# A change to a kernel

A Trainium2 kernel in raw Bass. Each change is traced through the code before it is run; then its result is given, and at the end why.

## The inputs

The reference program's inputs, by name, type and shape:

~~~text
x: float32 [64, 128, 256]
adj: int32 [64, 128, 128]
L0_gnn_Wq: float32 [256, 256]
L0_gnn_bq: float32 [256]
L0_gnn_Wk: float32 [256, 256]
L0_gnn_bk: float32 [256]
L0_gnn_Wv: float32 [256, 256]
L0_gnn_bv: float32 [256]
L0_gnn_Wo: float32 [256, 256]
L0_gnn_bo: float32 [256]
L0_gnn_gamma: float32 [256]
L0_gnn_beta: float32 [256]
L1_gnn_Wq: float32 [256, 256]
L1_gnn_bq: float32 [256]
L1_gnn_Wk: float32 [256, 256]
L1_gnn_bk: float32 [256]
L1_gnn_Wv: float32 [256, 256]
L1_gnn_bv: float32 [256]
L1_gnn_gamma: float32 [256]
L1_gnn_beta: float32 [256]
~~~

## The kernel

This version passes the check below. Parts that the changes do not touch are left out, as marked.

~~~python
from contextlib import ExitStack
import numpy as np
import concourse.bass as bass
from concourse import mybir
FP32 = mybir.dt.float32
F32R = mybir.dt.float32r
I32 = mybir.dt.int32
ALU = mybir.AluOpType
ACT = mybir.ActivationFunctionType
B, N, D, H = 64, 128, 256, 8
HD = D // H
G = 4
C = D // 128
T = 2 * N
PAIRS = B // 2
NUM_HOP = 4
ALPHA = 0.1
LN_EPS = 1e-05
SCALE = 1.0 / float(np.sqrt(HD))
MASKED = -1.0e30
BIG = 3.0e38
class Pair:
    def __init__(self, number):
        self.number = number
    def __add__(self, d):
        return Pair(self.number + d)
    def __sub__(self, d):
        return Pair(self.number - d)
    @property
    def parity(self):
        return self.number % 2
    @property
    def real(self):
        return 0 <= self.number < PAIRS
    @property
    def last_two(self):
        return PAIRS - 2 <= self.number < PAIRS
    def is_(self, number):
        return self.number == number
class Count:
    def __init__(self, sem, per):
        self.sem, self.per = sem, per
    def at(self, pair, j=None):
        j = self.per if j is None else j
        return max(0, self.per * pair.number + j)
class DmaCount:
# ... lines 47 to 55 stand in the diff
        def sb(name, shape, dt=FP32):
            return ctx.enter_context(nc.sbuf_tensor(name, shape, dt))
        def bank(name, n=1):
            return ctx.enter_context(nc.psum_tensor(name, [128, 512 * n], FP32))
        def count(name, per=1):
            return Count(ctx.enter_context(nc.semaphore(name)), per)
        def sem(name):
            return ctx.enter_context(nc.semaphore(name))
        def over_bc(name):
            return [[[count(f"{name}{l}_{b}{c}") for c in range(C)] for b in range(2)] for l in range(2)]
        def over_j(name):
            return [count(f"{name}{j}") for j in range(NUM_HOP)]
        P0, P1 = Pair(0), Pair(1)
        Q, R = Pair(PAIRS - 2), Pair(PAIRS - 1)
        NW = 7
        w_raw = [sb(f"w_raw{i}", [128, C, D]) for i in range(4, NW)]
        w_hi = sb("w_hi", [128, NW, C, D], F32R)
        w_lo = sb("w_lo", [128, NW, C, D], F32R)
        NR, NC = 6, 7
        BO0, GA0, BE0, BV1, GA1, BE1 = range(NR)
        BQ0c, BK0c, BQ1c, BK1c, BV0c, BE0c, GA0c = range(NC)
        row = sb("row", [128, NR, D])
# ... lines 78 to 80 left out
        bo_row = sb("bo_row", [128, 1, D])
        r_row = sb("r_row", [128, 1, D])
        b1_col = sb("b1_col", [128, 2, C])
        ident = sb("ident", [128, 128])
        mhalf = sb("mhalf", [128, 2])
        xt_in = [sb(f"xt_in{i}", [128, C, T]) for i in range(2)]
        x_in = [sb(f"x_in{i}", [128, 2, D]) for i in range(2)]
        adj_in = [sb(f"adj_in{i}", [128, 2, N], I32) for i in range(2)]
        mask = [sb(f"mask{i}", [128, 2, N]) for i in range(2)]
        def raw(i):
            if i < 4:
                return pT1[1][:, i // 2, 4 * (i % 2):4 * (i % 2) + 4, :].rearrange("p (c o) n -> p c (o n)", c=C)
# ... lines 93 to 97 left out
        sm = [sb(f"sm{l}", [128, 2, H, N]) for l in range(2)]
        nmax = [sb(f"nmax{l}", [128, 2, H]) for l in range(2)]
        ex = [sb(f"ex{l}", [128, 2, H, N]) for l in range(2)]
        tot = [sb(f"tot{l}", [128, 2, H]) for l in range(2)]
        rec = [sb(f"rec{l}", [128, 2, H]) for l in range(2)]
        pr = [sb(f"pr{l}", [128, 2, H, N]) for l in range(2)]
        v0 = sb("v0", [128, 2, D])
        v1 = [sb("v1", [128, 2, D]), w_raw[1]]
        v = [[v0, v0], v1]
        z0s = [sb("z0s", [128, 2, D]), w_raw[0]]
        pT0 = sb("pT0", [128, 2, H, N])
        pT1 = [sb(f"pT1_{i}", [128, 2, H, N]) for i in range(2)]
        pT = [[pT0, pT0], pT1]
        bst = [sb(f"bst{l}", [128, 2, 6]) for l in range(2)]
        mv = [sb(f"mv{l}", [128, 2, 2]) for l in range(2)]
        ve = [sb(f"ve{l}", [128, 2]) for l in range(2)]
        rstd = [sb(f"rstd{l}", [128, 2]) for l in range(2)]
        oh = sb("oh", [128, 2 * C, N], F32R)
        ol = sb("ol", [128, 2 * C, N], F32R)
        xb = sb("xb", [128, 2, D])
        y0 = sb("y0", [128, 2, D])
        xn = [sb(f"xn{i}", [128, 2, D]) for i in range(2)]
        zf = [sb(f"zf{i}", [128, 2, D]) for i in range(4)]
# ... lines 121 to 127 stand in the diff
        ps_k = [F[2], F[1]]
        ps_v = [F[0], F[2]]
        ps_T = [[[F[3], F[3]], [F[2], F[1]]],
                [[F[0], F[3]], [F[1], F[3]]]]
        ps_av, ps_wo, ps_x1 = F[1], F[1], F[1]
# ... lines 133 to 135 left out
        qr = [count(f"q{l}_ready", 2) for l in range(2)]
        kr = [count(f"k{l}_ready", 2) for l in range(2)]
        vr = [count(f"v{l}_ready", 2) for l in range(2)]
        sr = [count(f"s{l}_ready") for l in range(2)]
# ... lines 140 to 143 left out
        hr = over_j("hopT_ready")
        zr = over_j("hop_ready")
        q_s = [count(f"q{l}_saved") for l in range(2)]
        exps = [[count(f"exp{l}_{b}_done", 4) for b in range(2)] for l in range(2)]
        oh_s = count("oh_saved")
        x1h_s = count("x1h_saved")
        hT_s = over_j("hopT_saved")
        k_s = [count(f"k{l}_saved") for l in range(2)]
        v_s = [count(f"v{l}_saved") for l in range(2)]
        mx = over_bc("masked")
        rec_s = [[count(f"rec{l}_{b}_done") for b in range(2)] for l in range(2)]
# ... lines 155 to 160 left out
        bn_s = [count(f"bn{l}_done") for l in range(2)]
        ag_s = [count(f"aggr{l}_done") for l in range(2)]
        ve_s = [count(f"var_eps{l}_done") for l in range(2)]
        xn_s = [count(f"xn{b}_done") for b in range(2)]
        on_s = [count(f"out{b}_normed") for b in range(2)]
        z_s = over_j("hop_saved")
        pT_s = over_bc("pT_saved")
        xb_s = count("xb_done")
        pr_s = [[count(f"probs{l}_{b}_done") for b in range(2)] for l in range(2)]
        rstd_s = [count(f"rstd{l}_done") for l in range(2)]
        z0_s = count("z0s_done")
        xg_s = count("xn_scaled")
        xr_s = count("residual_done")
        zf_s = count("zf_done")
        og_s = count("out_scaled")
        o_s = count("out_done")
# ... lines 177 to 183 stand in the diff
        id_in = sem("ident_in")
        wh_s = sem("w_hi_done")
        wl_s = sem("w_lo_done")
        bq_s = sem("bq0s_done")
        sc_s = sem("spread_col_done")
        mh_s = sem("mhalf_done")
        fold_r = sem("folds_ready")
        rr_s = sem("r_row_begun")
# ... lines 192 to 197 stand in the diff
            return W_ORDER.index(i) + 1
        def run(step, begin, end):
            for t in range(begin, end):
                step(Pair(t))
        def both(r):
            return r.broadcast_to([128, 2, D])
# ... lines 204 to 206 left out
        def _(sp):
            def load_xt(p):
                if p.real:
                    sp.wait_ge(xl_s.sem, xl_s.at(p - 2))
                    sp.dma_start(xt_in[p.parity][:, :, :], x_t[bass.ds(p.number, 1)].rearrange("a p c t -> (a p) c t")
                                 ).then_inc(xt_s.sem(p), 16)
            def load_adj(p):
                if p.real:
                    sp.wait_ge(mask_s.sem, mask_s.at(p - 2))
                    sp.dma_start(adj_in[p.parity][:, :, :], adj[bass.ds(p.number * 2, 2)].rearrange("b n m -> n b m")
                                 ).then_inc(adj_s.sem(p), 16)
            def load_x(p):
                if p.real:
                    sp.wait_ge(xb_s.sem, xb_s.at(p - 2))
                    sp.dma_start(x_in[p.parity][:, :, :], x[bass.ds(p.number * 2, 2)].rearrange("b n d -> n b d")
                                 ).then_inc(x_s.sem(p), 16)
            def load_w(i):
                sp.dma_start(raw(i), w[i].rearrange("(c p) o -> p c o", p=128)).then_inc(w_in[i], 16)
            def store(p):
# ... lines 226 to 235 stand in the diff
            load_w(W_ORDER[1])
            sp.dma_start(col[:, :, :], cols).then_inc(col_in, 16)
            load_adj(P0)
            load_w(W_ORDER[2])
            sp.dma_start(ident[:, :], ident_d).then_inc(id_in, 16)
# ... lines 241 to 244 left out
            sp.dma_start(row[:, :, :], rows.partition_broadcast(128)).then_inc(row_in, 16)
            load_w(4)
            load_w(5)
            load_w(6)
            def step(t):
                load_xt(t + 2)
                store(t - 9)
# ... lines 252 to 257 stand in the diff
        def _(pe):
            parts = ((0, 0), (0, 1), (1, 0))
            def free(*after):
                for saved, p in after:
                    if p.real:
                        pe.wait_ge(saved.sem, saved.at(p))
                        return
            def weight(p, i):
                if p.is_(0):
                    pe.wait_ge(wh_s, turn(i))
                    pe.wait_ge(wl_s, turn(i))
            def project_T(l, i, c, dst, done):
                x_p, w_p = (xh[l], xl[l]), (w_hi, w_lo)
                for n, (a, e) in enumerate(parts):
                    for kc in range(C):
                        last = nc.tensor.matmul(dst[:, c * T:(c + 1) * T], w_p[e][:, i, kc, c * 128:(c + 1) * 128],
                                                x_p[a][:, kc, :], start=(n == 0 and kc == 0),
                                                stop=(n == 2 and kc == C - 1))
                last.then_inc(done.sem, 1)
            def project(x_p, b, i, dst, done):
                w_p = (w_hi, w_lo)
                for n, (a, e) in enumerate(parts):
                    for kc in range(C):
                        last = nc.tensor.matmul(dst[:, b * D:(b + 1) * D], x_p[a](kc), w_p[e][:, i, kc, :],
                                                start=(n == 0 and kc == 0), stop=(n == 2 and kc == C - 1))
                last.then_inc(done.sem, 1)
# ... lines 284 to 306 left out
            def scores(l, p):
                if p.real:
                    pe.wait_ge(q_s[l].sem, q_s[l].at(p))
                    pe.wait_ge(k_s[l].sem, k_s[l].at(p))
                    for b in range(2):
                        for c in range(C):
                            for g in range(G):
                                r = slice(32 * g, 32 * g + 32)
                                o = 512 * g + (b * C + c) * N
                                last = nc.tensor.matmul(psS[:, o:o + N], qT[l][r, c, b * N:(b + 1) * N],
                                                        kT[l][r, c, b * N:(b + 1) * N], start=True, stop=True)
                    last.then_inc(sr[l].sem, 1)
            def turn_probs(l, b, c, p):
                if p.real:
# ... lines 321 to 323 left out
                    for g in range(G):
                        last = nc.tensor.transpose(ps_T[l][b][c][:, g * N:(g + 1) * N], pr[l][:, b, G * c + g, :],
                                                   ident[:, :])
                    last.then_inc(tr[l][b][c].sem, 1)
            def spread(p_T, dst, src, done):
                for b in range(2):
                    for c in range(C):
                        for g in range(G):
                            h = G * c + g
                            o = b * D + c * N
                            last = nc.tensor.matmul(dst[32 * g:32 * g + 32, o:o + N], src[:, b, h * HD:(h + 1) * HD],
                                                    p_T[:, b, h, :], start=True, stop=True)
                last.then_inc(done.sem, 1)
            def attend(p):
                if p.real:
                    pe.wait_ge(v_s[0].sem, v_s[0].at(p))
                    for saved in pT_s[0][0] + pT_s[0][1]:
                        pe.wait_ge(saved.sem, saved.at(p))
# ... lines 342 to 348 left out
            def turn_x1(p):
                if p.real:
                    for b in range(2):
                        pe.wait_ge(xn_s[b].sem, xn_s[b].at(p))
                    for kc in range(C):
                        for b in range(2):
                            o = kc * T + b * N
                            last = nc.tensor.transpose(ps_x1[:, o:o + N], xn[p.parity][:, b, kc * 128:(kc + 1) * 128],
                                                       ident[:, :])
                    last.then_inc(x1r.sem, 1)
            def hop(j, p):
                if p.real:
                    if j:
                        pe.wait_ge(z_s[j - 1].sem, z_s[j - 1].at(p))
                    else:
                        pe.wait_ge(v_s[1].sem, v_s[1].at(p))
                        for saved in pT_s[1][0] + pT_s[1][1]:
                            pe.wait_ge(saved.sem, saved.at(p))
                    spread(pT1[p.parity], ps_h[j], z[p.parity] if j else v1[p.parity], hr[j])
            def turn_hop(j, p):
                if p.real:
                    pe.wait_ge(hT_s[j].sem, hT_s[j].at(p))
                    for b in range(2):
                        for c in range(C):
# ... lines 373 to 378 stand in the diff
                    pe.wait_ge(w_in[i], 16)
                    for kc in range(C):
                        last = nc.tensor.matmul((ps_fold_bo, ps_fold)[n][:, :D], spread_col[:, n, kc, :],
                                                raw(i)[:, kc, :], start=(kc == 0), stop=(kc == C - 1))
                    last.then_inc(fold_r, 1)
                for n, i in ((0, 4), (1, 5)):
                    pe.wait_ge(w_in[i], 16)
                    for c in range(C):
                        o = D + n * C + c
                        for kc in range(C):
                            last = nc.tensor.matmul(ps_fold[:, o:o + 1], raw(i)[:, kc, c * 128:(c + 1) * 128],
                                                    col[:, BE0c, kc:kc + 1], start=(kc == 0), stop=(kc == C - 1))
                last.then_inc(fold_r, 1)
            def begin():
# ... lines 393 to 401 left out
                free((v_s[0], Pair(0)))
# ... lines 403 to 646 left out
            def end():
# ... lines 648 to 814 left out
                hop(1, Pair(29))
# ... lines 816 to 819 left out
                free((hT_s[1], Pair(29)))
                turn_hop(3, Pair(28))
                free((hT_s[3], Pair(28)))
                values(1, 0, Pair(31))
                free((z_s[2], Pair(28)))
                turn_hop(1, Pair(29))
                free((z_s[3], Pair(28)))
                turn_probs(1, 0, 1, Pair(30))
                values(1, 1, Pair(31))
                free((z_s[1], Pair(29)))
# ... lines 830 to 832 left out
                free((v_s[1], Pair(31)))
                hop(2, Pair(29))
                free((pT_s[1][0][0], Pair(30)))
                hop(0, Pair(30))
                free((hT_s[2], Pair(29)))
                turn_hop(0, Pair(30))
                free((hT_s[0], Pair(30)))
                turn_hop(2, Pair(29))
                free((pT_s[1][1][1], Pair(30)))
                hop(1, Pair(30))
                free((z_s[0], Pair(30)))
                hop(3, Pair(29))
                free((z_s[2], Pair(29)))
                turn_hop(1, Pair(30))
                free((hT_s[1], Pair(30)))
                turn_probs(1, 0, 1, Pair(31))
                free((z_s[1], Pair(30)))
                turn_probs(1, 0, 0, Pair(31))
                free((pT_s[1][1][0], Pair(30)))
                turn_probs(1, 1, 0, Pair(31))
                free((pT_s[1][0][1], Pair(31)))
                turn_probs(1, 1, 1, Pair(31))
                free((hT_s[3], Pair(29)))
# ... lines 856 to 883 stand in the diff
        @block.scalar
        def _(act):
            def round_w(i):
                act.wait_ge(w_in[i], 16)
                if i < 4:
                    nc.scalar.activation(w_hi[:, i, :, :], raw(i), ACT.Copy).then_inc(wh_s, 1)
                else:
                    for kc in range(C):
                        last = nc.scalar.activation(w_hi[:, i, kc, :], raw(i)[:, kc, :], ACT.Copy,
                                                    scale=col[:, GA0c, kc:kc + 1])
                    last.then_inc(wh_s, 1)
            def save_v(l, p):
                if p.real:
                    act.wait_ge(vr[l].sem, vr[l].at(p))
                    if l:
                        act.wait_ge(hr[0].sem, hr[0].at(p - 2))
                        act.wait_ge(z0_s.sem, z0_s.at(p - 2))
                    else:
                        act.wait_ge(avr.sem, avr.at(p - 1))
                    nc.scalar.activation(v[l][p.parity][:, :, :], ps_v[l][:, :].rearrange("p (b d) -> p b d", b=2), ACT.Copy
                                         ).then_inc(v_s[l].sem, 1)
            def split_hi(p):
                if p.real:
                    act.wait_ge(xt_s.sem(p), xt_s.at(p))
                    act.wait_ge(vr[0].sem, vr[0].at(p - 1))
                    nc.scalar.activation(xh[0][:, :, :], xt_in[p.parity][:, :, :], ACT.Copy).then_inc(xh_s.sem, 1)
# ... lines 910 to 919 left out
            def save_pT(l, b, c, p):
                if p.real:
                    act.wait_ge(tr[l][b][c].sem, tr[l][b][c].at(p))
                    if l:
                        act.wait_ge(hr[NUM_HOP - 1].sem, hr[NUM_HOP - 1].at(p - 2))
# ... lines 925 to 941 left out
            def save_hop(j, p):
                if p.real:
                    act.wait_ge(hr[j].sem, hr[j].at(p))
                    if j == 0:
                        act.wait_ge(zr[NUM_HOP - 1].sem, zr[NUM_HOP - 1].at(p - 2))
                    nc.scalar.activation(hT[p.parity][:, :, :], ps_h[j][:, :].rearrange("p (a n) -> p a n", n=N),
                                         ACT.Copy, scale=1.0 - ALPHA).then_inc(hT_s[j].sem, 1)
# ... lines 949 to 1107 left out
            def end():
# ... lines 1109 to 1181 left out
                save_hop(1, Pair(28))
                save_hop(3, Pair(27))
# ... lines 1184 to 1193 left out
                save_hop(2, Pair(28))
# ... lines 1195 to 1198 left out
                save_hop(1, Pair(29))
                save_hop(3, Pair(28))
# ... lines 1201 to 1209 left out
                save_hop(2, Pair(29))
# ... lines 1211 to 1213 left out
                exp_two(1, 1, 0, 0, Pair(31))
                save_hop(1, Pair(30))
                save_hop(3, Pair(29))
                save_pT(1, 0, 1, Pair(31))
                save_pT(1, 0, 0, Pair(31))
# ... lines 1219 to 1228 stand in the diff
        @block.vector
        def _(dve):
            def split_w(i):
                dve.wait_ge(wh_s, turn(i))
                if i < 4:
                    nc.vector.tensor_tensor(w_lo[:, i, :, :], raw(i), w_hi[:, i, :, :].bitcast(FP32),
                                            ALU.subtract).then_inc(wl_s, 1)
                else:
                    for kc in range(C):
                        last = nc.vector.scalar_tensor_tensor(
                            out=w_lo[:, i, kc, :], in0=raw(i)[:, kc, :], scalar=col[:, GA0c, kc:kc + 1],
                            in1=w_hi[:, i, kc, :].bitcast(FP32), op0=ALU.mult, op1=ALU.subtract)
                    last.then_inc(wl_s, 1)
            def split_hi(p):
                if p.real:
                    dve.wait_ge(xt_s.sem(p), xt_s.at(p))
                    dve.wait_ge(vr[0].sem, vr[0].at(p - 1))
                    nc.vector.tensor_copy(xh[0][:, :, :], xt_in[p.parity][:, :, :]).then_inc(xh_s.sem, 1)
            def split_lo(p):
                if p.real:
                    dve.wait_ge(xh_s.sem, xh_s.at(p))
                    nc.vector.tensor_tensor(xl[0][:, :, :], xt_in[p.parity][:, :, :], xh[0][:, :, :].bitcast(FP32),
                                            ALU.subtract).then_inc(xl_s.sem, 1)
            def make_mask(p, last=(1, 0)):
                if p.real:
                    dve.wait_ge(adj_s.sem(p), adj_s.at(p))
                    read = mx[1][last[0]][last[1]]
                    dve.wait_ge(read.sem, read.at(p - 2))
                    nc.vector.tensor_scalar(mask[p.parity][:, :, :], adj_in[p.parity][:, :, :], 0.0, MASKED,
                                            ALU.is_equal, ALU.mult).then_inc(mask_s.sem, 1)
            def save_q(l, p):
                if p.real:
                    if p.is_(0):
# ... lines 1262 to 1265 left out
                    if l:
                        last = nc.vector.tensor_tensor(qT[l][:, :, :], raw, along(b1_col[:, 0, :]), ALU.add)
                    else:
                        last = nc.vector.scalar_tensor_tensor(out=qT[l][:, :, :], in0=raw, scalar=SCALE,
                                                              in1=along(bq0s[:, :]), op0=ALU.mult, op1=ALU.add)
                    last.then_inc(q_s[l].sem, 1)
# ... lines 1272 to 1280 left out
            def mask_scores(l, b, c, p):
                if p.real:
# ... lines 1283 to 1285 left out
                    for g in range(G):
                        h, o = G * c + g, 512 * g + (b * C + c) * N
                        last = nc.vector.tensor_tensor_reduce(
                            sm[l][:, b, h, :], psS[:, o:o + N], mask[p.parity][:, b, :], -1.0, BIG,
                            ALU.add, ALU.min, nmax[l][:, b, h:h + 1])
                    last.then_inc(mx[l][b][c].sem, 1)
# ... lines 1292 to 1296 left out
            def save_hop(j, p):
                if p.real:
                    dve.wait_ge(hr[j].sem, hr[j].at(p))
                    if j == 0:
                        dve.wait_ge(zr[NUM_HOP - 1].sem, zr[NUM_HOP - 1].at(p - 2))
                    nc.vector.tensor_scalar(hT[p.parity][:, :, :], ps_h[j][:, :].rearrange("p (a n) -> p a n", n=N),
                                            1.0 - ALPHA, None, ALU.mult).then_inc(hT_s[j].sem, 1)
# ... lines 1304 to 1315 left out
            def save_y(p):
                if p.real:
                    dve.wait_ge(wor.sem, wor.at(p))
                    dve.wait_ge(xb_s.sem, xb_s.at(p))
                    for used in xn_s:
                        dve.wait_ge(used.sem, used.at(p - 1))
                    nc.vector.tensor_tensor(y0[:, :, :], ps_wo[:, :].rearrange("p (b d) -> p b d", b=2), xb[:, :, :],
                                            ALU.add).then_inc(y_s.sem, 1)
            def statistics(l, p):
                if p.real:
                    if l:
                        dve.wait_ge(z_s[NUM_HOP - 1].sem, z_s[NUM_HOP - 1].at(p))
                    else:
                        dve.wait_ge(y_s.sem, y_s.at(p))
                    y = y1[p.parity] if l else y0
                    for b in range(2):
                        last = nc.vector.bn_stats(bst[l][:, b, :], y[:, b, :])
                    last.then_inc(bn_s[l].sem, 1)
            def aggregate(l, p):
                if p.real:
                    dve.wait_ge(bn_s[l].sem, bn_s[l].at(p))
                    for b in range(2):
                        if l and (p - 1).last_two:
                            dve.wait_ge(end_s[b], 1)
                        else:
                            used = (on_s if l else xn_s)[b]
                            dve.wait_ge(used.sem, used.at(p - 1))
                    for b in range(2):
                        last = nc.vector.bn_aggr(mv[l][:, b, :], bst[l][:, b, :])
                    last.then_inc(ag_s[l].sem, 1)
            def add_eps(l, p):
                if p.real:
                    dve.wait_ge(ag_s[l].sem, ag_s[l].at(p))
                    dve.wait_ge(rstd_s[l].sem, rstd_s[l].at(p - 1))
                    nc.vector.tensor_scalar(ve[l][:, :], mv[l][:, :, 1], LN_EPS, None, ALU.add).then_inc(ve_s[l].sem, 1)
            def normalise(l, b, p):
# ... lines 1352 to 1359 stand in the diff
                        y, dst, done = y0, xn[p.parity], xn_s[b]
                    nc.vector.tensor_scalar(dst[:, b, :], y[:, b, :], mv[l][:, b, 0:1], rstd[l][:, b:b + 1],
                                            ALU.subtract, ALU.mult).then_inc(done.sem, 1)
# ... lines 1363 to 1375 stand in the diff
                if p.real:
                    dve.wait_ge(zr[j].sem, zr[j].at(p))
                    if j == NUM_HOP - 1:
                        dve.wait_ge(zf_s.sem, zf_s.at(p))
                        for used in on_s:
                            dve.wait_ge(used.sem, used.at(p - 2))
                        dst, add = y1[p.parity], zf[p.number % 4]
                    else:
                        if j == 0:
                            dve.wait_ge(z0_s.sem, z0_s.at(p))
                            dve.wait_ge(hr[NUM_HOP - 1].sem, hr[NUM_HOP - 1].at(p - 2))
# ... lines 1387 to 1392 stand in the diff
                    dve.wait_ge(row_in, 16)
                    nc.vector.tensor_tensor(bo_row[:, 0, :], ps_fold_bo[:, :D], row[:, BO0, :], ALU.add
                                            ).then_inc(fold_s, 1)
                elif n == 1:
                    nc.vector.tensor_tensor(r_row[:, 0, :], ps_fold[:, :D], row[:, BE0, :], ALU.add
                                            ).then_inc(rr_s, 1)
                    dve.wait_ge(rr_s, 1)
                    nc.vector.tensor_tensor(r_row[:, 0, :], r_row[:, 0, :], row[:, BV1, :], ALU.add).then_inc(fold_s, 1)
                else:
                    nc.vector.tensor_tensor(b1_col[:, :, :], ps_fold[:, D:D + 2 * C].rearrange("p (w c) -> p w c", w=2),
                                            col[:, BQ1c:BK1c + 1, :], ALU.add).then_inc(fold_s, 1)
# ... lines 1404 to 1407 left out
            nc.vector.tensor_scalar(bq0s[:, :], col[:, BQ0c, :], SCALE, None, ALU.mult).then_inc(bq_s, 1)
# ... lines 1409 to 1596 left out
            def end():
# ... lines 1598 to 1647 left out
                add_hop(3, Pair(27))
                save_y(Pair(31))
                statistics(0, Pair(31))
                aggregate(0, Pair(31))
                add_eps(0, Pair(31))
                add_hop(1, Pair(28))
                statistics(1, Pair(27))
                normalise(0, 0, Pair(31))
                normalise(1, 0, Pair(26))
                normalise(0, 1, Pair(31))
                normalise(1, 1, Pair(26))
                aggregate(1, Pair(27))
                save_hop(0, Pair(29))
                add_eps(1, Pair(27))
                save_x1l(Pair(31))
                add_hop(0, Pair(29))
                add_hop(2, Pair(28))
                normalise(1, 0, Pair(27))
                reciprocals(1, 0, Pair(30))
                reciprocals(1, 1, Pair(30))
                normalise(1, 1, Pair(27))
# ... lines 1669 to 1671 left out
                add_hop(3, Pair(28))
                add_hop(1, Pair(29))
# ... lines 1674 to 1676 left out
                statistics(1, Pair(28))
                aggregate(1, Pair(28))
                save_hop(0, Pair(30))
                reciprocals(1, 0, Pair(31))
                add_eps(1, Pair(28))
                add_hop(0, Pair(30))
                add_hop(2, Pair(29))
                reciprocals(1, 1, Pair(31))
                add_hop(1, Pair(30))
# ... lines 1686 to 1717 stand in the diff
        @block.gpsimd
        def _(pool):
            nc.gpsimd.memset(mhalf[:, :], -0.5).then_inc(mh_s, 1)
            pool.wait_ge(mh_s, 1)
            def probabilities(l, b, p):
                if p.real:
# ... lines 1724 to 1726 left out
                    nc.gpsimd.tensor_tensor(pr[l][:, b, :, :], ex[l][:, b, :, :],
                                            rec[l][:, b, :].unsqueeze(2).broadcast_to([128, H, N]), ALU.mult
                                            ).then_inc(pr_s[l][b].sem, 1)
            def inverse_root(l, p):
                if p.real:
                    pool.wait_ge(ve_s[l].sem, ve_s[l].at(p))
                    for b in range(2):
                        if l and (p - 1).last_two:
                            pool.wait_ge(end_s[b], 1)
                        else:
                            used = (on_s if l else xn_s)[b]
                            pool.wait_ge(used.sem, used.at(p - 1))
                    nc.gpsimd.tensor_tensor(rstd[l][:, :], ve[l][:, :], mhalf[:, :], ALU.pow).then_inc(rstd_s[l].sem, 1)
            def add_bias(p):
                if p.real:
                    if p.is_(0):
# ... lines 1743 to 1745 left out
                    nc.gpsimd.tensor_tensor(xb[:, :, :], x_in[p.parity][:, :, :], both(bo_row[:, :, :]), ALU.add
                                            ).then_inc(xb_s.sem, 1)
            def scale_residual(p):
                if p.real:
                    if p.is_(0):
# ... lines 1751 to 1753 left out
                    pool.wait_ge(z_s[NUM_HOP - 1].sem, z_s[NUM_HOP - 1].at(p - 4))
                    nc.gpsimd.tensor_tensor(zf[p.number % 4][:, :, :], xn[p.parity][:, :, :], both(row[:, GA0:GA0 + 1, :]),
                                            ALU.mult).then_inc(xg_s.sem, 1)
            def shift_residual(p):
                if p.real:
                    if p.is_(0):
                        pool.wait_ge(fold_s, 2)
                    pool.wait_ge(xg_s.sem, xg_s.at(p))
                    nc.gpsimd.tensor_tensor(zf[p.number % 4][:, :, :], zf[p.number % 4][:, :, :], both(r_row[:, :, :]), ALU.add
                                            ).then_inc(xr_s.sem, 1)
            def restart_term(p):
                if p.real:
                    pool.wait_ge(v_s[1].sem, v_s[1].at(p))
                    pool.wait_ge(z_s[NUM_HOP - 2].sem, z_s[NUM_HOP - 2].at(p - 2))
                    pool.wait_ge(zf_s.sem, zf_s.at(p - 2))
                    nc.gpsimd.tensor_scalar(z0s[p.parity][:, :, :], v1[p.parity][:, :, :], ALPHA, 0.0, ALU.mult, ALU.add
                                            ).then_inc(z0_s.sem, 1)
            def last_term(p):
                if p.real:
                    pool.wait_ge(z0_s.sem, z0_s.at(p))
                    pool.wait_ge(xr_s.sem, xr_s.at(p))
                    nc.gpsimd.tensor_tensor(zf[p.number % 4][:, :, :], z0s[p.parity][:, :, :], zf[p.number % 4][:, :, :], ALU.add
                                            ).then_inc(zf_s.sem, 1)
            def scale_out(p):
# ... lines 1778 to 1790 stand in the diff
                probabilities(0, 1, Pair(0))
                add_bias(Pair(1))
                inverse_root(0, Pair(0))
                scale_residual(Pair(0))
                probabilities(0, 1, Pair(1))
                probabilities(0, 0, Pair(1))
                inverse_root(0, Pair(1))
# ... lines 1798 to 1809 left out
                inverse_root(0, Pair(2))
# ... lines 1811 to 1820 left out
                inverse_root(0, Pair(3))
# ... lines 1822 to 1828 left out
                inverse_root(0, Pair(4))
# ... lines 1830 to 1851 left out
            def end():
                inverse_root(1, Pair(24))
                restart_term(Pair(28))
                scale_out(Pair(24))
                shift_out(Pair(23))
                inverse_root(1, Pair(25))
                probabilities(0, 0, Pair(31))
                inverse_root(0, Pair(30))
# ... lines 1860 to 1863 left out
                inverse_root(1, Pair(26))
                scale_out(Pair(25))
# ... lines 1866 to 1869 left out
                shift_out(Pair(24))
                inverse_root(0, Pair(31))
                scale_residual(Pair(31))
                shift_out(Pair(25))
                inverse_root(1, Pair(27))
# ... lines 1875 to 1877 left out
                scale_out(Pair(26))
# ... lines 1879 to 1881 left out
                scale_out(Pair(27))
# ... lines 1883 to 1885 left out
                inverse_root(1, Pair(28))
                shift_out(Pair(26))
                scale_out(Pair(28))
                last_term(Pair(30))
                last_term(Pair(31))
                shift_out(Pair(27))
                shift_out(Pair(28))
# ... lines 1893 to 1904 stand in the diff
def kernel(**inputs):
    from concourse import bacc
    from concourse.bass_utils import run_bass_kernel_spmd
    def arr(name):
        return np.ascontiguousarray(inputs[name])
# ... lines 1910 to 1924 left out
    out = nc.dram_tensor("out", (B, N, D), FP32, kind="ExternalOutput").ap()
# ... lines 1926 to 1928 left out
~~~

## The check

Each version is built for the chip and then run in the instruction-level simulator with its race detector on. The run must end, and the outputs must be finite and agree with the reference within bounds. A version can fail by a data race, a semaphore race, a deadlock, NaN or inf, wrong values, a read of memory that it has not written, or a refusal by the build. The simulator fills memory that was never written with NaN and refuses most reads of bytes that still belong to an earlier tile.

## Change 1, to the kernel above

~~~diff
--- before.py
+++ after.py
@@ -47,9 +47,9 @@
     def __init__(self, sems):
         self.sems = sems
     def sem(self, pair):
-        return self.sems[pair.parity]
+        return self.sems[pair.number % len(self.sems)]
     def at(self, pair):
-        return 16 * max(0, pair.number // 2 + 1)
+        return 16 * max(0, pair.number // len(self.sems) + 1)
 def two_layers(nc, x, x_t, adj, w, rows, cols, ident_d, out):
     ctx = ExitStack()
     with ctx:
@@ -121,7 +121,7 @@
         hT = [sb(f"hT{i}", [128, 2 * C, N]) for i in range(2)]
         z = [sb(f"z{i}", [128, 2, D]) for i in range(2)]
         y1 = [sb(f"y1_{i}", [128, 2, D]) for i in range(2)]
-        o_t = [sb(f"o_t{i}", [128, 2, D]) for i in range(2)]
+        o_t = [sb(f"o_t{i}", [128, 2, D]) for i in range(4)]
         psS = bank("psS", 4)
         F = [bank(f"psF{i}") for i in range(4)]
         ps_q = [F[0], F[3]]
@@ -177,7 +177,7 @@
         xt_s = DmaCount([sem("xt_even"), sem("xt_odd")])
         adj_s = DmaCount([sem("adj_even"), sem("adj_odd")])
         x_s = DmaCount([sem("x_even"), sem("x_odd")])
-        st_s = DmaCount([sem("store_even"), sem("store_odd")])
+        st_s = DmaCount([sem(f"store{i}") for i in range(4)])
         w_in = [sem(f"w_in{i}") for i in range(NW)]
         row_in = sem("rows_in")
         col_in = sem("columns_in")
@@ -192,6 +192,12 @@
         fold_s = sem("folds_saved")
         scaled_s = [sem(f"last_scaled{b}") for b in range(2)]
         end_s = [sem(f"last_out{b}") for b in range(2)]
+        hop_r = [sem(f"last_hop{b}_ready") for b in range(2)]
+        hop_s = [sem(f"last_hop{b}_saved") for b in range(2)]
+        bn_b = [sem(f"last_bn{b}_done") for b in range(2)]
+        ag_b = [sem(f"last_aggr{b}_done") for b in range(2)]
+        ve_b = [sem(f"last_var_eps{b}_done") for b in range(2)]
+        rstd_b = [sem(f"last_rstd{b}_done") for b in range(2)]
         block = ctx.enter_context(nc.Block())
         W_ORDER = (0, 1, 2, 3, 4, 5, 6)
         def turn(i):
@@ -226,10 +232,10 @@
                 if p.last_two:
                     for b in range(2):
                         sp.wait_ge(end_s[b], p.number - Q.number + 1)
-                        sp.dma_start(out[p.number * 2 + b], o_t[p.parity][:, b, :]).then_inc(st_s.sem(p), 16)
+                        sp.dma_start(out[p.number * 2 + b], o_t[p.number % 4][:, b, :]).then_inc(st_s.sem(p), 16)
                 elif p.real:
                     sp.wait_ge(o_s.sem, o_s.at(p))
-                    sp.dma_start(out[bass.ds(p.number * 2, 2)].rearrange("b n d -> n b d"), o_t[p.parity][:, :, :]
+                    sp.dma_start(out[bass.ds(p.number * 2, 2)].rearrange("b n d -> n b d"), o_t[p.number % 4][:, :, :]
                                  ).then_inc(st_s.sem(p), 16)
             load_xt(P0)
             load_w(W_ORDER[0])
@@ -252,6 +258,8 @@
                 load_x(t + 1)
                 load_adj(t + 2)
             run(step, 0, PAIRS + 9)
+            for p in (Q - 2, Q - 1):
+                sp.wait_ge(st_s.sem(p), st_s.at(p))
             for p in (Q, R):
                 sp.wait_ge(st_s.sem(p), st_s.at(p) + 16)
         @block.tensor
@@ -373,6 +381,19 @@
                             o = b * D + c * 128
                             last = nc.tensor.transpose(ps_u[j][:, o:o + 128], hT[p.parity][:, b * C + c, :], ident[:, :])
                     last.then_inc(zr[j].sem, 1)
+            def last_hop(j, b):
+                if j:
+                    pe.wait_ge(hop_s[b], j)
+                else:
+                    pe.wait_ge(v_s[1].sem, v_s[1].at(R))
+                    for saved in pT_s[1][b]:
+                        pe.wait_ge(saved.sem, saved.at(R))
+                src = z[R.parity] if j else v1[R.parity]
+                for h in range(H):
+                    o = 512 * b + h * HD
+                    last = nc.tensor.matmul(psS[:, o:o + HD], pT1[R.parity][:, b, h, :], src[:, b, h * HD:(h + 1) * HD],
+                                            start=True, stop=True)
+                last.then_inc(hop_r[b], 1)
             def folds():
                 pe.wait_ge(sc_s, 1)
                 for n, i in ((0, 3), (1, 6)):
@@ -856,28 +877,20 @@
                 hop(2, Pair(30))
                 free((pT_s[1][1][1], Pair(31)))
                 turn_hop(3, Pair(29))
-                free((pT_s[1][0][0], Pair(31)))
-                hop(0, Pair(31))
+                last_hop(0, 0)
+                last_hop(0, 1)
                 free((hT_s[2], Pair(30)))
-                turn_hop(0, Pair(31))
-                free((hT_s[0], Pair(31)))
                 turn_hop(2, Pair(30))
+                last_hop(1, 0)
+                last_hop(1, 1)
                 free((z_s[3], Pair(29)))
-                hop(1, Pair(31))
-                free((z_s[0], Pair(31)))
                 hop(3, Pair(30))
-                free((z_s[2], Pair(30)))
-                turn_hop(1, Pair(31))
-                free((hT_s[1], Pair(31)))
+                last_hop(2, 0)
+                last_hop(2, 1)
+                free((hT_s[3], Pair(30)))
                 turn_hop(3, Pair(30))
-                free((hT_s[3], Pair(30)))
-                hop(2, Pair(31))
-                free((z_s[1], Pair(31)))
-                turn_hop(2, Pair(31))
-                free((hT_s[2], Pair(31)))
-                hop(3, Pair(31))
-                free((z_s[3], Pair(30)))
-                turn_hop(3, Pair(31))
+                last_hop(3, 0)
+                last_hop(3, 1)
             begin()
             run(step, 7, PAIRS)
             end()
@@ -1219,10 +1232,7 @@
                 save_pT(1, 1, 1, Pair(31))
                 save_pT(1, 1, 0, Pair(31))
                 save_hop(2, Pair(30))
-                save_hop(1, Pair(31))
                 save_hop(3, Pair(30))
-                save_hop(2, Pair(31))
-                save_hop(3, Pair(31))
             begin()
             run(step, 7, PAIRS)
             end()
@@ -1352,8 +1362,8 @@
                 if p.real and not (l and p.last_two):
                     dve.wait_ge(rstd_s[l].sem, rstd_s[l].at(p))
                     if l:
-                        dve.wait_ge(st_s.sem(p), st_s.at(p - 2))
-                        y, dst, done = y1[p.parity], o_t[p.parity], on_s[b]
+                        dve.wait_ge(st_s.sem(p), st_s.at(p - 4))
+                        y, dst, done = y1[p.parity], o_t[p.number % 4], on_s[b]
                     else:
                         dve.wait_ge(x1r.sem, x1r.at(p - 2))
                         dve.wait_ge(xg_s.sem, xg_s.at(p - 2))
@@ -1363,13 +1373,14 @@
             def finish(b, p):
                 if p.last_two:
                     n = p.number - Q.number + 1
-                    dve.wait_ge(rstd_s[1].sem, rstd_s[1].at(p))
-                    dve.wait_ge(st_s.sem(p), st_s.at(p - 2))
-                    nc.vector.scalar_tensor_tensor(out=o_t[p.parity][:, b, :], in0=y1[p.parity][:, b, :],
+                    dve.wait_ge(*((ag_b[b], 1) if p.is_(R.number) else (ag_s[1].sem, ag_s[1].at(p))))
+                    dve.wait_ge(st_s.sem(p), st_s.at(p - 4))
+                    nc.vector.scalar_tensor_tensor(out=o_t[p.number % 4][:, b, :], in0=y1[p.parity][:, b, :],
                                                    scalar=mv[1][:, b, 0:1], in1=row[:, GA1, :],
                                                    op0=ALU.subtract, op1=ALU.mult).then_inc(scaled_s[b], 1)
                     dve.wait_ge(scaled_s[b], n)
-                    nc.vector.scalar_tensor_tensor(out=o_t[p.parity][:, b, :], in0=o_t[p.parity][:, b, :],
+                    dve.wait_ge(*((rstd_b[b], 1) if p.is_(R.number) else (rstd_s[1].sem, rstd_s[1].at(p))))
+                    nc.vector.scalar_tensor_tensor(out=o_t[p.number % 4][:, b, :], in0=o_t[p.number % 4][:, b, :],
                                                    scalar=rstd[1][:, b:b + 1], in1=row[:, BE1, :],
                                                    op0=ALU.mult, op1=ALU.add).then_inc(end_s[b], 1)
             def add_hop(j, p):
@@ -1387,6 +1398,32 @@
                         dst, add = z[p.parity], z0s[p.parity]
                     nc.vector.tensor_tensor(dst[:, :, :], ps_u[j][:, :].rearrange("p (b d) -> p b d", b=2), add[:, :, :],
                                             ALU.add).then_inc(z_s[j].sem, 1)
+            def take_hop(j, b):
+                dve.wait_ge(hop_r[b], j + 1)
+                src = psS[:, 512 * b:512 * b + D]
+                if j < NUM_HOP - 1:
+                    if j == 0:
+                        dve.wait_ge(z0_s.sem, z0_s.at(R))
+                        dve.wait_ge(hr[NUM_HOP - 1].sem, hr[NUM_HOP - 1].at(R - 2))
+                    dst, add = z[R.parity], z0s[R.parity]
+                else:
+                    dve.wait_ge(zf_s.sem, zf_s.at(R))
+                    for used in on_s:
+                        dve.wait_ge(used.sem, used.at(R - 2))
+                    dst, add = y1[R.parity], zf[R.number % 4]
+                nc.vector.scalar_tensor_tensor(out=dst[:, b, :], in0=src, scalar=1.0 - ALPHA, in1=add[:, b, :],
+                                               op0=ALU.mult, op1=ALU.add).then_inc(hop_s[b], 1)
+            def last_statistics(b):
+                dve.wait_ge(hop_s[b], NUM_HOP)
+                nc.vector.bn_stats(bst[1][:, b, :], y1[R.parity][:, b, :]).then_inc(bn_b[b], 1)
+            def last_aggregate(b):
+                dve.wait_ge(bn_b[b], 1)
+                dve.wait_ge(end_s[b], 1)
+                nc.vector.bn_aggr(mv[1][:, b, :], bst[1][:, b, :]).then_inc(ag_b[b], 1)
+            def last_eps(b):
+                dve.wait_ge(ag_b[b], 1)
+                dve.wait_ge(rstd_s[1].sem, rstd_s[1].at(Q))
+                nc.vector.tensor_scalar(ve[1][:, b:b + 1], mv[1][:, b, 1:2], LN_EPS, None, ALU.add).then_inc(ve_b[b], 1)
             def save_fold(n):
                 dve.wait_ge(fold_r, 3 if n else 1)
                 if n == 0:
@@ -1686,32 +1723,34 @@
                 normalise(1, 0, Pair(28))
                 normalise(1, 1, Pair(28))
                 add_hop(3, Pair(29))
-                save_hop(0, Pair(31))
+                take_hop(0, 0)
+                take_hop(0, 1)
                 statistics(1, Pair(29))
                 aggregate(1, Pair(29))
-                add_hop(0, Pair(31))
                 add_hop(2, Pair(30))
                 add_eps(1, Pair(29))
-                add_hop(1, Pair(31))
-                add_hop(3, Pair(30))
+                take_hop(1, 0)
+                take_hop(1, 1)
                 normalise(1, 1, Pair(29))
                 normalise(1, 0, Pair(29))
+                take_hop(2, 0)
+                take_hop(2, 1)
+                add_hop(3, Pair(30))
                 statistics(1, Pair(30))
                 aggregate(1, Pair(30))
-                add_hop(2, Pair(31))
                 add_eps(1, Pair(30))
-                normalise(1, 0, Pair(30))
                 finish(0, Pair(30))
-                normalise(1, 1, Pair(30))
                 finish(1, Pair(30))
-                add_hop(3, Pair(31))
-                statistics(1, Pair(31))
-                aggregate(1, Pair(31))
-                add_eps(1, Pair(31))
-                normalise(1, 1, Pair(31))
+                take_hop(3, 0)
+                last_statistics(0)
+                take_hop(3, 1)
+                last_aggregate(0)
+                last_statistics(1)
+                last_eps(0)
+                last_aggregate(1)
+                last_eps(1)
+                finish(0, Pair(31))
                 finish(1, Pair(31))
-                normalise(1, 0, Pair(31))
-                finish(0, Pair(31))
             begin()
             run(step, 7, PAIRS)
             end()
@@ -1778,13 +1817,18 @@
                 if p.real and not p.last_two:
                     for b in range(2):
                         pool.wait_ge(on_s[b].sem, on_s[b].at(p))
-                    nc.gpsimd.tensor_tensor(o_t[p.parity][:, :, :], o_t[p.parity][:, :, :], both(row[:, GA1:GA1 + 1, :]),
+                    nc.gpsimd.tensor_tensor(o_t[p.number % 4][:, :, :], o_t[p.number % 4][:, :, :], both(row[:, GA1:GA1 + 1, :]),
                                             ALU.mult).then_inc(og_s.sem, 1)
             def shift_out(p):
                 if p.real and not p.last_two:
                     pool.wait_ge(og_s.sem, og_s.at(p))
-                    nc.gpsimd.tensor_tensor(o_t[p.parity][:, :, :], o_t[p.parity][:, :, :], both(row[:, BE1:BE1 + 1, :]),
+                    nc.gpsimd.tensor_tensor(o_t[p.number % 4][:, :, :], o_t[p.number % 4][:, :, :], both(row[:, BE1:BE1 + 1, :]),
                                             ALU.add).then_inc(o_s.sem, 1)
+            def last_root(b):
+                pool.wait_ge(ve_b[b], 1)
+                pool.wait_ge(end_s[b], 1)
+                nc.gpsimd.tensor_tensor(rstd[1][:, b:b + 1], ve[1][:, b:b + 1], mhalf[:, b:b + 1], ALU.pow
+                                        ).then_inc(rstd_b[b], 1)
             def begin():
                 add_bias(Pair(0))
                 probabilities(0, 0, Pair(0))
@@ -1893,12 +1937,9 @@
                 inverse_root(1, Pair(29))
                 scale_out(Pair(29))
                 inverse_root(1, Pair(30))
-                scale_out(Pair(30))
                 shift_out(Pair(29))
-                inverse_root(1, Pair(31))
-                scale_out(Pair(31))
-                shift_out(Pair(30))
-                shift_out(Pair(31))
+                last_root(0)
+                last_root(1)
             begin()
             run(step, 7, PAIRS)
             end()
~~~

### Trace

1. The hunks in order.
- `DmaCount.sem` and `.at` now divide by `len(self.sems)`.
- `o_t` grows from 2 to 4 slots of [128, 2, 256], and `st_s` from 2 to 4 semaphores.
- Twelve new semaphores: `hop_r`, `hop_s`, `bn_b`, `ag_b`, `ve_b`, `rstd_b`, two each.
- `store` indexes `o_t` by `p.number % 4`, and SP gains tail waits for pairs 28 and 29.
- PE gains `last_hop(j, b)` into `psS` banks 0 and 1. The tail loses `hop` and `turn_hop` of pair 31.
- ACT loses `save_hop(1..3, 31)`.
- DVE: `normalise` and `finish` use `at(p - 4)`; `finish` waits for the aggregate first and the root later. New are `take_hop`, `last_statistics`, `last_aggregate` and `last_eps`, with a reordered tail.
- Pool: `% 4` slots, new `last_root(b)`, and `inverse_root(1, 31)` removed.

2. Counts. With two semaphores, `number % 2` and `number // 2 + 1` give the old values for xt, adj and x. With four stores, pair 0 gives 16 on store0, and p - 4 = -4 or -1 gives 0. Middle trip: `normalise(1, b, 17)` waits store1 >= 16*(13//4+1) = 64, from pairs 1, 5, 9, 13. That is four stores, exact. Pair 30 waits store2 >= 112 (pairs 2 to 26, seven stores). Its two half stores bring store2 to 144, and the tail asks `at(Q) + 16` = 144. Pair 31 does the same on store3. Pairs 28 and 29 end at 128, the new tail value.

3. Could another DMA help meet one of these waits? The next store on a semaphore starts only after its `normalise` or `finish` passed the wait for the previous one. The halves of pair 30 overlap each other, but the only wait beyond 112 is for the full 144. This respects the Trainium skill's DMA page, which warns that increments of two DMAs in flight can mix.

4. Space. Growth is 4096 B per partition. The printed tensors sum to about 177 KB; allowing 16 KB for xh, xl, qT, kT and 2 KB for columns gives about 196 KB against roughly 213 KB usable. Semaphores come to about 140. The space is not close.

5. `last_hop` arithmetic. lhsT is `pT1[1][:, b, h, :]`, [m, n], and rhs is `src[:, b, 32h:32h+32]`, [m, 32]. The output is [n, 32] at column 512b + 32h. The old path gave [d, n] at partition 32g, then transposed to column c*128 + 32g + d = 32h + d. The layout matches. K = M = 128, output within 256 columns of one bank, every matmul `start=True`, nothing accumulates. Clearing the bank's written-bits therefore harms nothing.

6. Is `psS` free? Bank 0 held g = 0 scores of all four (b, c), yet `last_hop(0, 0)` waits only `pT_s[1][0]`. Could DVE still read b = 1 there? PE has already passed `turn_probs(1, 1, 0, 31)` and `(1, 1, 1, 31)`, and `free((pT_s[1][1][1], Pair(31)))` waits for a transpose made from those probabilities. The waits inside `turn_probs` are left out; data flow through mask, exp, probabilities and transpose gives the order. Bank 0 is not being read by then.

7. Reuse of the two banks. `last_hop(j, b)` waits `hop_s[b] >= j`, so `take_hop(j-1, b)` has finished reading bank b. `take_hop(j, b)` waits `hop_r[b] >= j + 1`, which also ends PE's read of `z[1][:, b]` before it is rewritten. The other b is in another bank, so no collision arises. The first write of `z[1]` waits `hr[3].at(29)`, its last old reader.

8. Removed frees on F banks. The definitions of `ps_h` and `ps_u` are left out, but the old frees imply ps_h = F0, F3, F2, F2 and ps_u = F2, F0, F0, F3. Question: `turn_hop(2, 30)` lost `hT_s[0]` of 31; who frees F0? Its last content is `turn_probs(1, 0, 0, 31)`, and `last_hop(0, 0)` waits `pT_s[1][0][0]` at 31. `hop(3, 30)` needs F2 from `hop(2, 30)`: `hT_s[2]` at 30 is awaited. `turn_hop(3, 30)` needs F3 from `turn_hop(3, 29)`: `z_s[3]` at 29 is awaited. All three are covered.

9. Deadlock walk.
- DVE `add_hop(3, 29)` needs `turn_hop(3, 29)`, ahead of all `last_hop` calls.
- `take_hop(0, *)` needs `z0_s` = 32. Pool reaches `restart_term(31)` before `last_term(31)`. Nearby Pool waits concern pair 28, whose normalises come earlier on DVE, and `z_s[2]` at 29 is earlier too.
- `add_hop(2, 30)` needs `turn_hop(2, 30)`, right after `last_hop(0, 1)`.
- `take_hop(1, *)` feeds `last_hop(2, *)`, which sits after `hop(3, 30)`; that hop needs `z_s[2]` at 30, already produced.
- `add_hop(3, 30)` needs `turn_hop(3, 30)`, behind `last_hop(2, 1)`, which needs `hop_s[1]` = 2, given earlier. ACT's `save_hop(3, 30)` no longer queues behind `save_hop(1, 31)`.
- `finish(0, 30)` needs `inverse_root(1, 30)`, behind `scale_out(29)` and its `on_s` at 29. Those normalises are earlier on DVE.
No cycle appears.

10. Is a wait left for a count that no longer arrives? Printed waits at 31 on `hr`, `hT_s`, `zr`, `z_s`, `ag_s[1]` and `rstd_s[1]` are gone; `finish` for R uses `ag_b` and `rstd_b`. Others ask p - 1, p - 2 or p - 4.

11. Small tiles, pair 31. `bst[1][:, b]` is overwritten after `finish(*, 30)` waited `ag_s` at 30. `mv[1][:, b]` waits `end_s[b] >= 1`; `add_eps(1, 30)` had read it, ordered through `rstd_s` at 30, awaited inside `finish`. `ve[1][:, b]` waits `rstd_s[1].at(Q)`, its Pool reader. `rstd[1][:, b]` waits `end_s[b] >= 1`, its last DVE reader. `last_aggregate(1)` touches `mv[:, 1]` while `last_eps(0)` reads `mv[:, 0]`: disjoint. The VectorE page says DRAIN does not make same-engine reads safe; each producer here has its semaphore awaited.

12. `y1[1]`: `take_hop(3, b)` waits `on_s` at 29 and `zf_s` at 31, adding `zf[3]`. `finish` computes (y - mean)*gamma, then times rstd plus beta, with `scaled_s[b] >= 2` and `rstd_b[b] >= 1` before the second op. Correct value.

13. Operands. `take_hop` has one PSUM input, one SBUF input and an SBUF output, both [128, 256]. The Pool `pow` works on [128, 1] SBUF slices. `wait_ge(*tuple)` unpacks two arguments. All are legal.

14. Weighing. No fault was found. The riskiest new access is `last_hop(0, 0)` into `psS` bank 0, closed by `free((pT_s[1][1][1], Pair(31)))` and the `pT_s[1][b]` waits. What remains is unseen lines, such as the bank table. The forecast is a pass.

Verdict before the run: it passes the check (chance of passing: 89 in 100).

### Result

The version passed the check. It also gave the right result on a Trainium2 chip.

## Why change 1 passed

A near version failed with a semaphore race:

~~~text
SemaphoreRace: DVE (I-18411) waits for semaphore $203 store_odd >= 176, which can be met by SP (I-295) (incremented it to 176) and also by SP (I-301) (incremented it to 192): on hardware the wait may pass after either.
~~~

From that version to this one:

~~~diff
--- before.py
+++ after.py
@@ -48,7 +48,7 @@
         self.sems = sems
     def sem(self, pair):
-        return self.sems[pair.parity]
+        return self.sems[pair.number % len(self.sems)]
     def at(self, pair):
-        return 16 * max(0, pair.number // 2 + 1)
+        return 16 * max(0, pair.number // len(self.sems) + 1)
 def two_layers(nc, x, x_t, adj, w, rows, cols, ident_d, out):
     ctx = ExitStack()
@@ -178,5 +178,5 @@
         adj_s = DmaCount([sem("adj_even"), sem("adj_odd")])
         x_s = DmaCount([sem("x_even"), sem("x_odd")])
-        st_s = DmaCount([sem("store_even"), sem("store_odd")])
+        st_s = DmaCount([sem(f"store{i}") for i in range(4)])
         w_in = [sem(f"w_in{i}") for i in range(NW)]
         row_in = sem("rows_in")
@@ -259,4 +259,6 @@
                 load_adj(t + 2)
             run(step, 0, PAIRS + 9)
+            for p in (Q - 2, Q - 1):
+                sp.wait_ge(st_s.sem(p), st_s.at(p))
             for p in (Q, R):
                 sp.wait_ge(st_s.sem(p), st_s.at(p) + 16)
~~~

The easiest place to break was the reuse of `o_t` slots. With four slots, `dve.wait_ge(st_s.sem(p), st_s.at(p - 4))` leaves the stores of p - 4 and p - 2 free to be in flight together.

The near version kept `store_even` and `store_odd`. Its wait for `store_odd >= 176` is likely the one of pair 25: 16 * (21 // 2 + 1) = 176. By the same count, I-295 is likely pair 21's store and I-301 pair 23's, which raises the semaphore to 192. Pair 23 uses slot 3 and pair 21 slot 1, so no slot reuse held store 23 back, and by the message nothing else did, until that wait had passed or until store 21 had landed. The message states the checker's rule. The Trainium skill's DMA page gives the hardware reason: engines finish independently, so two DMAs in flight on one semaphore can fill each other's count. It asks for one semaphore per in-flight slot.

`st_s = DmaCount([sem(f"store{i}") for i in range(4)])`, with `pair.number % len(self.sems)`, supplies that. Pair 25 waits for `store1` to reach 16 * (21 // 4 + 1) = 96, and the next store on `store1` is pair 25's own, issued after that wait.

Pairs 28 and 29 now have semaphores apart from pairs 30 and 31, so SP waits for them too, at 128 each.

The trace in hindsight. Steps 2 and 3 decided it: the recounted values 64, 112, 128 and 144 hold, and step 3 names the ordering that the near version lacked.

Step 6 is false where it says `last_hop(0, 0)` "waits only `pT_s[1][0]`": it also waits `v_s[1]` at R. The closure of bank 0 stands.

Step 6 rested partly on the omitted waits inside `turn_probs`. Step 8 inferred `ps_h` and `ps_u` from the old frees, and step 9 relied on omitted Pool lines for `restart_term(31)`. Step 4's total included allowances and an estimated semaphore count. The pass shows no reported race, deadlock or refusal from these in the simulator run. It does not prove the inferred bank table. The separate chip run gave the right result.

To carry over. When a change deepens the buffers behind DMA stores and loosens the reuse wait to match, check that each in-flight slot has its own semaphore, or that every increment a wait does not count is ordered after that wait or after the increments it counts, and that the final waits cover every slot.
